# A change to a kernel

A Trainium2 kernel in raw Bass. Each change is traced through the code before it is run; then its result is given, and at the end why.

## The inputs

From the reference program:

~~~python
kernel_name = 'mk_dlrm_tower_d1_rec_r8_5e5980'
~~~

The reference program's inputs, by name, type and shape:

~~~text
r_dense_features: float32 [2048, 128]
ids: int32 [2048, 26]
tbl_0: float32 [1000, 128]
tbl_1: float32 [1250, 128]
tbl_2: float32 [12500, 128]
tbl_3: float32 [125000, 128]
tbl_4: float32 [1000, 128]
tbl_5: float32 [1000, 128]
tbl_6: float32 [12500, 128]
tbl_7: float32 [1250, 128]
tbl_8: float32 [1000, 128]
tbl_9: float32 [12500, 128]
tbl_10: float32 [12500, 128]
tbl_11: float32 [12500, 128]
tbl_12: float32 [1250, 128]
tbl_13: float32 [1000, 128]
tbl_14: float32 [12500, 128]
tbl_15: float32 [1250, 128]
tbl_16: float32 [12500, 128]
tbl_17: float32 [1000, 128]
tbl_18: float32 [12500, 128]
tbl_19: float32 [1250, 128]
tbl_20: float32 [1250, 128]
tbl_21: float32 [1250, 128]
tbl_22: float32 [1250, 128]
tbl_23: float32 [1000, 128]
tbl_24: float32 [1250, 128]
tbl_25: float32 [1000, 128]
W_top1: float32 [607, 512]
b_top1: float32 [512]
W_top2: float32 [512, 256]
b_top2: float32 [256]
W_top3: float32 [256, 1]
~~~

## The kernel

This version passes the check below. Lines that stand in the diff are not repeated here, as marked.

~~~python
from contextlib import ExitStack
import concourse.bass as bass
from concourse import mybir
P = 128
ALU = mybir.AluOpType
# ... lines 6 to 18 stand in the diff
    H1, H2 = w1.shape[1], w2.shape[1]
    M1, M2 = H1 // P, H2 // P
    PAIRS = N * (N - 1) // 2
    R = 2 * P
    ROUNDS = B // R
    assert D == P and B % (2 * R) == 0 and w1.shape[0] == 2 * D + PAIRS and N == VECTORS
    PASSES = ROUNDS // 2
    Q = 4
    UNITS = 2
    QS = P // (UNITS * Q)
    COLS = 15
    JG = -(-COLS // Q)
    count = [min(JG, COLS - g * JG) for g in range(Q)]
# ... lines 32 to 38 stand in the diff
    SLOT = 64
    assert QS * SLOT == 2 * 512 and PAIR <= SLOT
    NR = N - len(SPREAD)
    groups = [list(range(a, min(a + 4, NR))) for a in range(0, NR, 4)]
    NG = len(groups)
    X = len(SPREAD)
    V = tables[SPREAD[0] - 1].shape[0]
    KP = 125
    KH = 4
# ... lines 48 to 59 stand in the diff
        def ps(name, shape):
            return ctx.enter_context(nc.psum_tensor(name, shape, F32))
# ... lines 62 to 102 stand in the diff
        def split_count(n):
            return PIECES.index(n) + 1
        def piece(n, hi):
            if n < X:
                return (t_hi if hi else t_lo)[0:KP, T0[n]:T0[n + 1]].rearrange("p t d -> p (t d)")
            a, b = W_PIECES[n - X]
# ... lines 109 to 135 stand in the diff
        pads_zero = sem("pads_zero")
        dense_w_in = sem("dense_w_in")
        mlp_w_in = sem("mlp_w_in")
        dense_w_sum = sem("dense_w_sum")
        x_hi_made = sem("x_hi_made")
        x_lo_made = sem("x_lo_made")
        idx_in = [sem(f"idx_in{v}") for v in range(4)]
        dense_in = [sem(f"dense_in{u}") for u in range(2)]
        gathered = [[sem(f"gathered{u}_{k}") for k in range(NG)] for u in range(2)]
        tiles_begun = sem("tiles_begun")
        weights_left = sem("weights_left")
        pauses_begun = sem("pauses_begun")
        pauses_made = sem("pauses_made")
# ... lines 149 to 155 stand in the diff
        dots_done = sem("dots_done")
        inter_by_act = sem("inter_by_act")
        inter_by_dve = sem("inter_by_dve")
        quadrants_begun = sem("quadrants_begun")
        h1_done = sem("h1_done")
        relu1_done = sem("relu1_done")
        h2_done = sem("h2_done")
# ... lines 163 to 169 stand in the diff
            return isinstance(i, int)
        def items_made(i, r, k=0):
# ... lines 172 to 181 stand in the diff
                step((i, 1), (i, 0))
                step((i + 1, 0), (i, 1))
            last_step(PASSES - 1)
        block = ctx.enter_context(nc.Block())
        @block.sync
        def _(sp):
            def load_idx(i, v):
                sp.dma_start(idx[v][:], ids[bass.ds(i * (4 * P) + v * P, P), :]).then_inc(idx_in[v], 16)
            def load_dense(i, v):
                u = v % 2
                sp.dma_start(rows[u][:, 0, :], dense[bass.ds(i * (4 * P) + v * P, P), :]).then_inc(dense_in[u], 16)
            def load_table(n):
# ... lines 194 to 201 stand in the diff
                    load_dense(0, n)
                    load_idx(0, n + 1)
            load_idx(0, 3)
# ... lines 205 to 232 stand in the diff
            def pause(i, v, n):
                if static(i) and i == 0 and v == 0 and n == 0:
                    pool.wait_ge(ident_made, 1)
                else:
                    pool.wait_ge(pauses_made, i * (4 * PAUSES) + v * PAUSES + n)
                pool.sem_inc(pauses_begun, 1)
                pool.memset(unread, 0.0).then_inc(pauses_made, 1)
            def gather_tile(i, v, first):
                pool.wait_ge(idx_in[v], i * 16 + 16)
                pool.wait_ge(transposed, i * (4 * NG) + groups_of(v - 1))
                pool.sem_inc(tiles_begun, 1)
                for k, group in enumerate(groups):
                    for s in group:
                        if s == NR - 8 and first and v == 1:
                            pool.wait_ge(lo_made, split_count(DENSE_W))
                            pool.sem_inc(weights_left, 1)
                        if ORDER[s]:
# ... lines 250 to 262 stand in the diff
            pool.memset(ident[:], 1.0).then_inc(ident_set, 1)
            pool.wait_ge(ident_set, 1)
            pool.affine_select(out=ident[:], in_=ident[:], compare_op=ALU.is_equal, fill=0.0, base=0,
                               pattern=[[-1, P]], channel_multiplier=1).then_inc(ident_made, 1)
            for v in range(4):
                gather_tile(0, v, True)
            with pool.Fori(0, PASSES - 1) as i:
                for v in range(4):
                    gather_tile(i + 1, v, False)
        @block.tensor
        def _(pe):
            def transpose_rows(i, v, ks):
                u = v % 2
                for k in ks:
                    group = groups[k]
                    kk = v * NG + k
                    n_gathers = len([s for s in group if ORDER[s]])
                    pe.wait_ge(gathered[u][k], i * (32 * n_gathers) + (v // 2 + 1) * 16 * n_gathers)
                    if k == 0:
                        pe.wait_ge(dense_in[u], i * 32 + (v // 2 + 1) * 16)
                    freed = vecs_by_dve if kk % 2 else vecs_by_act
                    pe.wait_ge(freed, i * (2 * NG) + kk // 2 + 1)
# ... lines 285 to 291 stand in the diff
                    end = (v + 1) * NG
                    pe.wait_ge(vecs_by_act, i * (2 * NG) + (end + 1) // 2 + 1)
                    pe.wait_ge(vecs_by_dve, i * (2 * NG) + end // 2 + 1)
                    if v % 2 == 0:
                        pe.wait_ge(fetched, items_made(i, v // 2))
# ... lines 297 to 345 stand in the diff
                        pe.wait_ge(relu1_done, i * (2 * M1) + r * M1 + m - 1)
                    for at in range(3 * (JG + 1)):
                        if at < 2 * (JG + 1):
                            jj, w, x = at // 2, (w_hi, w_lo)[at % 2], x_hi
# ... lines 350 to 356 stand in the diff
            def layer2(i, r, m):
                if m == 0:
                    pe.wait_ge(mlp_w_in, 64)
                    pe.wait_ge(relu1_done, i * (2 * M1) + (r + 1) * M1)
                for k in range(M1):
                    last = pe.matmul(mlp_ps[m], w2_sb[:, k, m * P:(m + 1) * P], h1_sb[:, k, :],
                                     start=(k == 0), stop=(k == M1 - 1))
                last.then_inc(h2_done, 1)
            def layer3(i, r):
                pe.wait_ge(relu2_done, i * (2 * M2) + (r + 1) * M2)
                for k in range(M2):
                    last = pe.matmul(mlp_ps[0][0:1], w3_sb[:, k:k + 1], h2_sb[:, k, :],
# ... lines 369 to 423 stand in the diff
                transpose_rows(i, 2, range(NG))
                layer1(i, 0, 0)
                dots(i, 2, 0)
                layer1(i, 0, 1, 2)
                dots(i, 2, 1)
                transpose_rows(i, 3, (0, 1))
                layer1(i, 0, 3)
                transpose_rows(i, 3, (2,))
                layer2(i, 0, 0)
                layer2(i, 0, 1)
                transpose_rows(i, 3, (3, 4))
                dots(i, 3, 0)
                layer3(i, 0)
                dots(i, 3, 1)
                layer1(i, 1, *range(M1))
                layer2(i, 1, 0)
                layer2(i, 1, 1)
                layer3(i, 1)
            passes(pe, step, last_step)
        def copy_vecs(eng, copy, i, v, k, done):
            kk = v * NG + k
            a, n = groups[k][0], len(groups[k])
            eng.wait_ge(transposed, i * (4 * NG) + groups_of(0) + kk + 1)
            copy(vecs[v // 2][:, v % 2, :, a:a + n],
                 vec_ps[kk % 2][:, 0:n * P].rearrange("p (f b) -> p b f", f=n)).then_inc(done, 1)
        def products_of(q, a, n):
            o = q % 2 * N
            return dots_ps[q * 32:q * 32 + N, :, o + a:o + a + n].rearrange("p s j -> p j s")
        def inter_of(u, q, g, a, n):
            return inter[g * 32:g * 32 + N, a:a + n, u * (Q * QS) + q * QS:u * (Q * QS) + (q + 1) * QS]
        def in_turn(x):
# ... lines 455 to 467 stand in the diff
                if n == DENSE_W:
                    act.wait_ge(dense_w_sum, 1)
                nc.scalar.copy(piece(n, True), staged_piece(n)).then_inc(hi_made, 1)
            def take_vectors(i, v, *ks):
                for k in ks:
# ... lines 473 to 492 stand in the diff
                        act.wait_ge(mlp_w_in, 64)
                    act.wait_ge(h1_done, i * (2 * M1) + r * M1 + m + 1)
                    nc.scalar.activation(h1_sb[:, m, :], mlp_ps[m % 2], ACT.Relu,
                                         bias=b1_sb[:, m:m + 1]).then_inc(relu1_done, 1)
            def rectify2(i, r, *ms):
                for m in ms:
                    act.wait_ge(h2_done, i * (2 * M2) + r * M2 + M2)
                    nc.scalar.activation(h2_sb[:, m, :], mlp_ps[m], ACT.Relu,
                                         bias=b2_sb[:, m:m + 1]).then_inc(relu2_done, 1)
            def step(now, prev):
                i, r = now
# ... lines 504 to 552 stand in the diff
                take_products(i, 2, 0)
                rectify1(i, 0, 1, 2)
                take_products(i, 2, 1)
                take_vectors(i, 3, 1)
                rectify1(i, 0, 3)
                split_input(i, 2)
                rectify2(i, 0, 0, 1)
                take_vectors(i, 3, 3)
                take_products(i, 3, 0)
                take_products(i, 3, 1)
                split_input(i, 3)
                rectify1(i, 1, *range(M1))
                rectify2(i, 1, 0, 1)
# ... lines 566 to 598 stand in the diff
                dve.tensor_tensor(piece(n, False), staged_piece(n), piece(n, True).bitcast(F32),
                                  ALU.subtract).then_inc(lo_made, 1)
            def make_mask():
                dve.wait_ge(mask_begun, 1)
                dve.tensor_copy(mask_f, mask_i).then_inc(mask_steps, 1)
                dve.wait_ge(mask_steps, 1)
                for g in range(Q):
                    mine = slice(g * 32, (g + 1) * 32)
                    dve.tensor_scalar(mask_f[mine], mask_f[mine], -float(g * (32 + JG) + SECOND // 2), None,
                                      ALU.add).then_inc(mask_steps, 1)
                dve.wait_ge(mask_steps, Q + 1)
                dve.tensor_tensor(mask_f, mask_f, mask_f, ALU.mult).then_inc(mask_steps, 1)
                dve.wait_ge(mask_steps, Q + 2)
                dve.tensor_scalar(mask[:], mask_f, 40.0, None, ALU.is_gt).then_inc(mask_steps, 1)
                dve.wait_ge(mask_steps, Q + 3)
                dve.memset(inter[:], 0.0).then_inc(pads_zero, 1)
                dve.memset(vecs[0][:, :, :, N:], 0.0).then_inc(pads_zero, 1)
            def sum_dense_weights():
                dve.wait_ge(dense_w_in, 16)
                dve.wait_ge(staged[DENSE_W], 16)
                dense_part = staged_piece(DENSE_W)
                dve.tensor_tensor(dense_part, dense_part, w_dense2, ALU.add).then_inc(dense_w_sum, 1)
            def take_vectors(i, v, *ks):
                for k in ks:
                    assert (v * NG + k) % 2 == 1
# ... lines 624 to 630 stand in the diff
                        dve.copy_predicated(
                            inter_of(u, q, g, a, n),
# ... lines 633 to 676 stand in the diff
                else:
                    split(LAST_W)
# ... lines 679 to 691 stand in the diff
                take_vectors(i, 2, 1, 3)
                merge_products(i, 2, 0)
                merge_products(i, 2, 1)
                take_vectors(i, 3, 0, 2)
                split_input(i, 2)
                take_vectors(i, 3, 4)
                merge_products(i, 3, 0)
                keep_y(i, 0)
                merge_products(i, 3, 1)
                split_input(i, 3)
                keep_y(i, 1)
            passes(dve, step, last_step)
TABLES = [f"tbl_{f}" for f in range(26)]
INPUTS = ["r_dense_features", "ids", *TABLES, "W_top1", "b_top1", "W_top2", "b_top2", "W_top3"]
def columns_of_pairs():
    pairs = {}
    for c in range(15):
        for i in range(VECTORS):
            if 0 < (i - c) % VECTORS <= 13:
                pairs[i, c] = c
            elif 1 <= c <= 12 and i != c + 14:
                pairs[i, c] = c + 14
    assert len({frozenset(p) for p in ((i, j) for (i, _), j in pairs.items())}) == len(pairs) == 351
    return pairs
def lay_out_w1(w1):
    import numpy as np
    n, d = VECTORS, 128
    laid = np.zeros((128, 5, w1.shape[1]), w1.dtype)
    for (i, c), j in columns_of_pairs().items():
        g, jj = divmod(c, 4)
        a, b = sorted((ORDER[i], ORDER[j]))
        laid[32 * g + i, jj] = w1[d + a * n - a * (a + 1) // 2 + b - a - 1]
    laid[:, 4] = w1[:d]
    return laid.reshape(128, -1)
def kernel(**inputs):
    import numpy as np
    import concourse.bacc as bacc
    from concourse.bass_utils import run_bass_kernel_spmd
# ... lines 730 to 743 stand in the diff
~~~

## The check

Each version is built for the chip and then run in the instruction-level simulator with its race detector on. The run must end, and the outputs must be finite and agree with the reference within bounds. A version can fail by a data race, a semaphore race, a deadlock, NaN or inf, wrong values, a read of memory that it has not written, or a refusal by the build. The simulator fills memory that was never written with NaN and refuses most reads of bytes that still belong to an earlier tile.

## Change 1, to the kernel above

~~~diff
--- before.py
+++ after.py
@@ -6,13 +6,12 @@
 ACT = mybir.ActivationFunctionType
 F32 = mybir.dt.float32
 I32 = mybir.dt.int32
-F16 = mybir.dt.float16
 U32 = mybir.dt.uint32
 F32R = mybir.dt.float32r
 VECTORS = 27
 SPREAD = (1, 5, 6, 9, 14, 18, 24, 26, 2)
 ORDER = [f for f in range(VECTORS) if f not in SPREAD] + list(SPREAD)
-def dlrm_tower(nc, dense, ids, ids_spread_rows, tables, w1, w1_laid, b1, w2, b2, w3, out):
+def dlrm_tower(nc, dense, ids, ids_by_item, tables, w1, w1_laid, b1, w2, b2, w3, out):
     B, D = dense.shape
     F = len(tables)
     N = F + 1
@@ -32,7 +31,7 @@
     SECOND = 14
     merged = [(max(1, g * JG), min(12, g * JG + JG - 1) - max(1, g * JG) + 1) for g in range(Q)]
     PER_UNIT = Q * Q
-    NA, ND = UNITS * PER_UNIT + 1, UNITS * PER_UNIT
+    NA = ND = UNITS * PER_UNIT
     U = UNITS * 2
     NP = 32
     PAIR = 2 * N
@@ -48,12 +47,13 @@
     KT = [tables[f - 1].shape[0] // KP for f in SPREAD]
     T0 = [sum(KT[:n]) for n in range(X + 1)]
     LONG, SHORT = max(KT), min(KT)
-    assert all(tables[f - 1].shape[0] == KP * KT[n] and KT[n] in (LONG, SHORT) for n, f in enumerate(SPREAD))
-    assert KP * LONG <= 2048
-    halves = [-(-kt // KH) for kt in KT]
-    H0 = [sum(halves[:n]) for n in range(X + 1)]
+    assert all(tables[f - 1].shape[0] == KP * KT[n] for n, f in enumerate(SPREAD))
+    PARTS = [{8: ((0, 4), (4, 4)), 10: ((0, 3), (3, 3), (6, 2), (8, 2))}[kt] for kt in KT]
+    H0 = [sum(len(p) for p in PARTS[:n]) for n in range(X + 1)]
     H = H0[X]
-    assert X == 9 and NG == 5 and halves == [2] * 8 + [3]
+    RING = 4
+    NB = 3
+    assert X == 9 and NG == 5 and H % RING == 0 and X % NB == 0
     with ExitStack() as ctx:
         def sb(name, shape, dt=F32):
             return ctx.enter_context(nc.sbuf_tensor(name, shape, dt))
@@ -62,41 +62,37 @@
         def sem(name):
             return ctx.enter_context(nc.semaphore(name))
         ident = sb("ident", [P, P])
-        idx = [sb(f"idx{v}", [P, F], I32) for v in range(4)]
+        idx_sb = sb("idx_sb", [P, 4, NR - 1], I32)
+        idx = [idx_sb[:, v] for v in range(4)]
         rows = [sb(f"rows{u}", [P, NR, D]) for u in range(2)]
         vecs = [sb(f"vecs{s}", [P, 2, P, NP]) for s in range(2)]
-        inter = sb("inter", [P, JG + 1, P])
+        inter = sb("inter", [P, JG, P])
         x_hi = sb("x_hi", [P, JG + 1, R], F32R)
         x_lo = sb("x_lo", [P, JG + 1, R], F32R)
         w_hi = sb("w_hi", [P, JG + 1, H1], F32R)
         w_lo = sb("w_lo", [P, JG + 1, H1], F32R)
         w2_sb = sb("w2_sb", [P, M1, H2])
-        w3_sb = sb("w3_sb", [P, M2])
-        b1_sb = sb("b1_sb", [P, M1])
-        b2_sb = sb("b2_sb", [P, M2])
+        small = sb("small", [P, M1 + 2 * M2])
+        b1_sb, b2_sb, w3_sb = small[:, 0:M1], small[:, M1:M1 + M2], small[:, M1 + M2:]
         h1_sb = sb("h1_sb", [P, M1, R])
         h2_sb = h1_sb[:, 0:M2, :]
         w_dense1 = rows[1][:, NR - 8:NR - 4, :].rearrange("p s d -> p (s d)")
         w_dense2 = rows[1][:, NR - 4:NR, :].rearrange("p s d -> p (s d)")
         assert H1 == 4 * D
-        ids_wide = sb("ids_wide", [P, 2 * B], F16)
-        ids_i = ids_wide[32:32 + X].bitcast(I32)
-        y_sb = ids_wide[32:33].bitcast(F32)
-        ids_t = ids_wide[0:X, 0:B + R]
-        pick = ids_wide[0:X, B + R:B + R + X * P].rearrange("p (k q) -> p k q", q=P)
-        unread = ids_wide[64:P, 0:8 * P].bitcast(F32)
-        pick_f = vecs[0][:].rearrange("p t b n -> p (t b n)")[0:X, 0:X * P].rearrange("p (k q) -> p k q", q=P)
+        ids_sb = sb("ids_sb", [P, NB, R], I32)
+        y_wide = sb("y_wide", [P, 2 * R])
+        y_sb = y_wide[0:1].rearrange("p (r n) -> p r n", r=2)
+        unread = y_wide[64:P]
         row_of_i = [inter[:, n, 0:kt].bitcast(I32) for n, kt in enumerate((LONG, SHORT))]
         mask_i = inter[:, 2, 0:JG].bitcast(I32)
         mask_f = inter[:, 3, 0:JG]
-        row_of = {kt: sb(f"row_of{kt}", [P, kt]) for kt in (LONG, SHORT)}
         t_hi = sb("t_hi", [P, T0[X], D], F32R)
         t_lo = sb("t_lo", [P, T0[X], D], F32R)
         mask = sb("mask", [P, JG], I32)
-        onehot = [[sb(f"onehot{b}_{h}", [P, KH, R], F32R) for h in range(2)] for b in range(2)]
+        onehot = [sb(f"onehot{n}", [P, KH, R], F32R) for n in range(RING)]
         W_PIECES = ((0, 2), (4, 5), (2, 4))
         FIRST_W, DENSE_W, LAST_W = range(X, X + 3)
-        PIECES = [0, 1, 2, 3, 4, 5, DENSE_W, 6, 7, 8, FIRST_W, LAST_W]
+        PIECES = [0, 1, 2, 3, 4, 5, DENSE_W, *range(6, X), FIRST_W, LAST_W]
         N_PIECES = X + len(W_PIECES)
         SIZE = SHORT * D
         assert 8 * SIZE <= 2 * P * NP and SIZE == 2 * H1 == M1 * R and sorted(PIECES) == list(range(N_PIECES))
@@ -109,27 +105,24 @@
             return (w_hi if hi else w_lo)[:, a:b, :].rearrange("p j n -> p (j n)")
         def staged_piece(n):
             if n < X:
-                at = n % 8 * SIZE
+                at = (n if n < 8 else (n - 8) * 2) * SIZE
                 return vecs[1][:].rearrange("p t b n -> p (t b n)")[0:KP, at:at + KT[n] * D]
             if n == DENSE_W:
                 return w_dense1
             return h1_sb[:].rearrange("p m r -> p (m r)")
         vec_ps = [ps(f"vec_ps{k}", [P, 512]) for k in range(2)]
         dots_ps = ps("dots_ps", [P, QS, SLOT])
-        ids_ps = ps("ids_ps", [P, 512])[:, 0:R]
+        row_ps = ps("row_ps", [P, 512])
+        row_of = {LONG: row_ps[:, 0:LONG], SHORT: row_ps[:, LONG:LONG + SHORT]}
         fetch_ps = ps("fetch_ps", [P, 512])[:, 0:R]
         mlp_ps = [ps(f"mlp_ps{m}", [P, 512])[:, 0:R] for m in range(2)]
         ident_set = sem("ident_set")
         ident_made = sem("ident_made")
-        picks_zero = sem("picks_zero")
-        picks_made = sem("picks_made")
-        picks_cast = sem("picks_cast")
         rows_counted = sem("rows_counted")
         rows_cast = sem("rows_cast")
+        ids_in = [sem(f"ids_in{n}") for n in range(NB)]
         mask_begun = sem("mask_begun")
         mask_steps = sem("mask_steps")
-        ids_in = sem("ids_in")
-        ids_cast = sem("ids_cast")
         staged = [sem(f"staged{n}") for n in range(N_PIECES)]
         hi_made = sem("hi_made")
         lo_made = sem("lo_made")
@@ -149,7 +142,6 @@
         transposed = sem("transposed")
         vecs_by_act = sem("vecs_by_act")
         vecs_by_dve = sem("vecs_by_dve")
-        ids_spread = sem("ids_spread")
         compared = sem("compared")
         onehot_used = sem("onehot_used")
         fetched = sem("fetched")
@@ -163,7 +155,8 @@
         relu2_done = sem("relu2_done")
         y_done = sem("y_done")
         y_kept = sem("y_kept")
-        out_written = sem("out_written")
+        y_free = sem("y_free")
+        out_written = [sem(f"out_written{r}") for r in range(2)]
         def groups_of(tiles):
             return (tiles + 2) * NG
         def static(i):
@@ -172,10 +165,10 @@
             return i * (2 * X) + (r + 1) * X + k
         def halves_made(i, r, k=0):
             return i * (2 * H) + (r + 1) * H + H0[k]
-        def buffer(k, h):
-            return onehot[(k + h // 2) % 2][h % 2]
-        def blocks_of(k, h):
-            return range(h * KH, min(h * KH + KH, KT[k]))
+        def part_buffer(k, h):
+            return onehot[(H0[k] + h) % RING]
+        def ids_count(i, r, k):
+            return i * (2 * (X // NB) * 16) + ((r + 1) * (X // NB) + k // NB + 1) * 16
         def passes(eng, step, last_step):
             step((0, 0), None)
             with eng.Fori(0, PASSES - 1) as i:
@@ -194,8 +187,17 @@
                 src = tables[SPREAD[n] - 1].rearrange("(p t) d -> p (t d)", t=KT[n])
                 for a, b in ((0, 112), (112, KP)):
                     sp.dma_start(staged_piece(n)[a:b], src[a:b]).then_inc(staged[n], 16)
+            def load_ids(i, r, k):
+                r, k = r + k // X, k % X
+                if not (static(i) and i == 0 and r == -1 and k < NB):
+                    done = halves_made(i, r) + H0[k - NB + 1] if k >= NB else halves_made(i, r) - H + H0[X + k - NB + 1]
+                    sp.wait_ge(compared, done)
+                sp.dma_start(ids_sb[0:KP, k % NB, :],
+                             ids_by_item[k:k + 1, bass.ds((i * 2 + r + 1) * R, R)].to_broadcast([KP, R])).then_inc(
+                    ids_in[k % NB], 16)
             load_idx(0, 0)
-            sp.dma_start(ids_i[:], ids_spread_rows).then_inc(ids_in, 16)
+            for k in range(NB):
+                load_ids(0, -1, k)
             for n in range(8):
                 load_table(n)
                 if n < 2:
@@ -205,28 +207,49 @@
             sp.dma_start(staged_piece(DENSE_W), w1_laid[:, 4 * H1:5 * H1]).then_inc(staged[DENSE_W], 16)
             sp.dma_start(w_dense2, w1[D + PAIRS:2 * D + PAIRS, :]).then_inc(dense_w_in, 16)
             sp.dma_start(staged_piece(FIRST_W), w1_laid[:, 0:2 * H1]).then_inc(staged[FIRST_W], 16)
-            sp.wait_ge(lo_made, split_count(1))
-            load_table(8)
+            for k in range(NB, X + NB):
+                load_ids(0, -1, k)
+                for n in range(8, X):
+                    if k == n - 3:
+                        sp.wait_ge(lo_made, split_count((n - 8) * 2 + 1))
+                        load_table(n)
             with nc.allow_non_contiguous_dma(reason="a few hundred numbers, once"):
-                sp.dma_start(b1_sb[:], b1.rearrange("(m p) -> p m", p=P)).then_inc(mlp_w_in, 16)
-                sp.dma_start(b2_sb[:], b2.rearrange("(m p) -> p m", p=P)).then_inc(mlp_w_in, 16)
-                sp.dma_start(w3_sb[:], w3.rearrange("(m p) o -> p (m o)", p=P)).then_inc(mlp_w_in, 16)
+                sp.dma_start(b1_sb, b1.rearrange("(m p) -> p m", p=P)).then_inc(mlp_w_in, 16)
+                sp.dma_start(b2_sb, b2.rearrange("(m p) -> p m", p=P)).then_inc(mlp_w_in, 16)
+                sp.dma_start(w3_sb, w3.rearrange("(m p) o -> p (m o)", p=P)).then_inc(mlp_w_in, 16)
             sp.dma_start(w2_sb[:], w2.rearrange("(m p) n -> p m n", p=P)).then_inc(mlp_w_in, 16)
             sp.wait_ge(lo_made, split_count(FIRST_W))
             sp.dma_start(staged_piece(LAST_W), w1_laid[:, 2 * H1:4 * H1]).then_inc(staged[LAST_W], 16)
-            def refill(i, v, more):
+            def refill(i, v):
                 sp.wait_ge(transposed, i * (4 * NG) + groups_of(v + 1))
                 load_dense(*((i, v + 2) if v < 2 else (i + 1, v - 2)))
-                if more:
-                    load_idx(i + 1, v)
-            with sp.Fori(0, PASSES - 1) as i:
-                for v in range(4):
-                    refill(i, v, True)
+                load_idx(i + 1, v)
+            def write_y(i, r):
+                sp.wait_ge(y_kept, i * 2 + r + 1)
+                sp.dma_start(out[bass.ds((i * 2 + r) * R, R), :].rearrange("t o -> o t"), y_sb[:, r, :]).then_inc(
+                    out_written[r], 16)
+            def step(now, prev):
+                i, r = now
+                for k in range(NB, X + NB):
+                    load_ids(i, r, k)
+                    if k == 4:
+                        refill(i, r * 2)
+                    if k == 6:
+                        refill(i, r * 2 + 1)
+                if prev:
+                    write_y(*prev)
+            def last_step(i):
+                write_y(i, 0)
+                write_y(i, 1)
+            for r in range(2):
+                sp.sem_inc(out_written[r], 16)
+            passes(sp, step, last_step)
+            for r in range(2):
+                sp.wait_ge(out_written[r], 16 + 16 * PASSES)
+            for n in range(NB):
+                sp.wait_ge(ids_in[n], 16 * (ROUNDS * (X // NB) + 1))
             for v in range(2):
-                refill(PASSES - 1, v, False)
-            sp.wait_ge(y_kept, ROUNDS)
-            sp.dma_start(out.rearrange("t o -> o t"), y_sb[:]).then_inc(out_written, 16)
-            sp.wait_ge(out_written, 16)
+                sp.wait_ge(idx_in[v], 16 * (PASSES + 1))
         @block.gpsimd
         def _(pool):
             PAUSES = NR - 1
@@ -250,13 +273,9 @@
                             f = ORDER[s]
                             nc.gpsimd.indirect_dma_start(
                                 out=rows[v % 2][:, s, :], out_offset=None, in_=tables[f - 1][:, :],
-                                in_offset=bass.IndirectOffsetOnAxis(ap=idx[v][:, f - 1:f].bitcast(U32), axis=0),
+                                in_offset=bass.IndirectOffsetOnAxis(ap=idx[v][:, s - 1:s].bitcast(U32), axis=0),
                             ).then_inc(gathered[v % 2][k], 16)
                             pause(i, v, s - 1)
-            pool.memset(pick_f[:], 0.0).then_inc(picks_zero, 1)
-            pool.wait_ge(picks_zero, 1)
-            pool.affine_select(out=pick_f[:], in_=pick_f[:], compare_op=ALU.not_equal, fill=1.0, base=0,
-                               pattern=[[-1, X], [0, P]], channel_multiplier=1).then_inc(picks_made, 1)
             for n, kt in enumerate((LONG, SHORT)):
                 pool.iota(row_of_i[n], pattern=[[1, kt]], base=0, channel_multiplier=kt).then_inc(rows_counted, 1)
             pool.iota(mask_i, pattern=[[-1, JG]], base=0, channel_multiplier=1).then_inc(mask_begun, 1)
@@ -285,7 +304,7 @@
                     for n, s in enumerate(group):
                         last = pe.transpose(vec_ps[kk % 2][:, n * P:(n + 1) * P], rows[u][:, s, :], ident[:])
                     last.then_inc(transposed, 1)
-            def dots(i, v, u, spread=None):
+            def dots(i, v, u):
                 vs = vecs[v // 2][:, v % 2]
                 first = static(i) and i == 0 and v == 0
                 if u == 0:
@@ -297,49 +316,33 @@
                     if first:
                         pe.wait_ge(pads_zero, 2)
                 if not (first and u == 0):
-                    pe.wait_ge(inter_by_act, i * (4 * NA) + v * NA + u * (1 + PER_UNIT))
+                    pe.wait_ge(inter_by_act, i * (4 * NA) + v * NA + u * PER_UNIT)
                     pe.wait_ge(inter_by_dve, i * (4 * ND) + v * ND + u * PER_UNIT)
                 for h in range(2):
-                    if h and spread:
-                        pe.wait_ge(compared, spread[2])
                     for n in range(QS):
                         b = u * UNITS * 2 * QS + h * 2 * QS + n * 2
                         last = pe.matmul(dots_ps[h * 64:h * 64 + 64, n, 0:PAIR],
                                          vs[:, b:b + 2, :].rearrange("p b f -> p (b f)"), vs[:, b:b + 2, 0:N],
                                          start=True, stop=True)
-                        if h and spread and n == 0:
-                            spread_ids(*spread[:2])
                     last.then_inc(dots_done, 1)
-            def spread_ids(round_, k):
-                pe.matmul(ids_ps, pick[:, k, :], ids_t[:, bass.ds(round_ * R, R)],
-                          start=True, stop=True).then_inc(ids_spread, 1)
-            def fetch(k, items, halves_before, spread=None):
-                for h in range(halves[k]):
-                    pe.wait_ge(compared, halves_before + h + 1)
-                    if h == 0:
-                        if not (static(items) and items == 0):
-                            pe.wait_ge(fetched, items)
-                    if h == halves[k] - 1 and spread:
-                        pe.wait_ge(compared, spread[2])
-                    for n, t in enumerate(blocks_of(k, h)):
+            def fetch(i, r, k):
+                items, before = items_made(i, r, k), halves_made(i, r, k)
+                for h, (a, n) in enumerate(PARTS[k]):
+                    pe.wait_ge(compared, before + h + 1)
+                    if h == 0 and not (static(items) and items == 0):
+                        pe.wait_ge(fetched, items)
+                    for t in range(a, a + n):
                         for part in (t_hi, t_lo):
-                            last = pe.matmul(fetch_ps, part[0:KP, T0[k] + t, :], buffer(k, h)[0:KP, n, :],
+                            last = pe.matmul(fetch_ps, part[0:KP, T0[k] + t, :], part_buffer(k, h)[0:KP, t - a, :],
                                              start=(t == 0 and part is t_hi),
                                              stop=(t == KT[k] - 1 and part is t_lo))
-                            if spread and h == halves[k] - 1 and n == 0 and part is t_hi:
-                                spread_ids(*spread[:2])
                     last.then_inc(onehot_used, 1)
-            def spread_of(i, r, k):
-                return i * 2 + r + 1 + k // X, k % X, halves_made(i, r + k // X, k % X)
-            def fetch_item(i, r, k):
-                spread = {0: 1, 1: 3, 3: 4, 4: 6, 6: 8, 8: 9}
-                fetch(k, items_made(i, r, k), halves_made(i, r, k), spread_of(i, r, spread[k]) if k in spread else None)
             def layer1(i, r, *ms):
-                tiles = i * 4 + (r + 1) * 2
+                parts = i * 8 + (r + 1) * 4
                 for m in ms:
                     if m == 0:
                         pe.wait_ge(lo_made, N_PIECES)
-                        pe.wait_ge(x_hi_made, tiles)
+                        pe.wait_ge(x_hi_made, parts)
                         if not (static(i) and i == 0 and r == 0):
                             pe.wait_ge(y_kept, i * 2 + r)
                     elif m >= 2:
@@ -350,7 +353,7 @@
                         else:
                             jj, w, x = at - 2 * (JG + 1), w_hi, x_lo
                             if m == 0 and jj == 0:
-                                pe.wait_ge(x_lo_made, tiles)
+                                pe.wait_ge(x_lo_made, parts)
                         last = pe.matmul(mlp_ps[m % 2], w[:, jj, m * P:(m + 1) * P], x[:, jj, :],
                                          start=(at == 0), stop=(at == 3 * (JG + 1) - 1))
                     last.then_inc(h1_done, 1)
@@ -369,55 +372,49 @@
                                      start=(k == 0), stop=(k == M2 - 1))
                 last.then_inc(y_done, 1)
             pe.sem_inc(transposed, groups_of(0))
-            pe.wait_ge(picks_cast, 1)
-            pe.wait_ge(ids_cast, 1)
-            spread_ids(0, 0)
             def step(now, prev):
                 i, r = now
                 v = r * 2
                 if prev:
                     transpose_rows(i, v, (0, 1))
-                    fetch_item(i, r, 0)
+                    fetch(i, r, 0)
                     transpose_rows(i, v, (2, 3, 4))
                     layer1(*prev, 0)
                 else:
                     for k in range(X):
-                        pe.wait_ge(compared, H0[k + 1])
-                        if k == X - 1:
-                            pe.wait_ge(ids_cast, 2)
-                        spread_ids((k + 1) // X, (k + 1) % X)
                         pe.wait_ge(lo_made, split_count(k))
-                        fetch(k, k, H0[k])
+                        fetch(0, -1, k)
                         if k == 4:
                             pe.wait_ge(ident_made, 1)
-                        if k >= 4:
+                        if 4 <= k < 9:
                             transpose_rows(i, v, (k - 4,))
-                    fetch_item(i, r, 0)
-                dots(i, v, 0, spread_of(i, r, 2))
-                fetch_item(i, r, 1)
+                    fetch(i, r, 0)
+                dots(i, v, 0)
+                fetch(i, r, 1)
                 if prev:
                     layer1(*prev, 1)
                     layer1(*prev, 2)
                 else:
                     transpose_rows(i, v + 1, (0, 1))
-                fetch_item(i, r, 2)
+                fetch(i, r, 2)
                 dots(i, v, 1)
                 if prev:
                     transpose_rows(i, v + 1, (0, 1))
+                if prev:
                     layer1(*prev, 3)
                 transpose_rows(i, v + 1, (2, 3, 4))
-                fetch_item(i, r, 3)
-                dots(i, v + 1, 0, spread_of(i, r, 5))
-                fetch_item(i, r, 4)
+                fetch(i, r, 3)
+                dots(i, v + 1, 0)
+                fetch(i, r, 4)
                 if prev:
                     layer2(*prev, 0)
-                fetch_item(i, r, 5)
-                dots(i, v + 1, 1, spread_of(i, r, 7))
-                fetch_item(i, r, 6)
+                fetch(i, r, 5)
+                dots(i, v + 1, 1)
+                fetch(i, r, 6)
                 if prev:
                     layer2(*prev, 1)
-                fetch_item(i, r, 7)
-                fetch_item(i, r, 8)
+                fetch(i, r, 7)
+                fetch(i, r, 8)
                 if prev:
                     layer3(*prev)
             def last_step(i):
@@ -455,13 +452,11 @@
             return x.rearrange("p (h s two) -> p h two s", two=2, s=QS)
         @block.scalar
         def _(act):
-            def copy_fetched(slot, k, halves_used):
-                act.wait_ge(onehot_used, halves_used)
-                nc.scalar.copy(vecs[slot][:, :, :, NR + k],
-                               fetch_ps.rearrange("p (t b) -> p t b", t=2)).then_inc(fetched, 1)
-            def copy_items(i, r, *ks):
+            def copy_fetched(i, r, *ks):
                 for k in ks:
-                    copy_fetched((r + 1) % 2, k, halves_made(i, r, k) + halves[k])
+                    act.wait_ge(onehot_used, halves_made(i, r, k) + len(PARTS[k]))
+                    nc.scalar.copy(vecs[(r + 1) % 2][:, :, :, NR + k],
+                                   fetch_ps.rearrange("p (t b) -> p t b", t=2)).then_inc(fetched, 1)
             act.sem_inc(vecs_by_act, 1)
             def split(n):
                 act.wait_ge(staged[n], 32 if n < X else 16)
@@ -473,20 +468,20 @@
                     assert (v * NG + k) % 2 == 0
                     copy_vecs(act, nc.scalar.copy, i, v, k, vecs_by_act)
             def take_products(i, v, u):
-                if u == 0:
-                    if not (static(i) and i == 0 and v == 0):
-                        act.wait_ge(x_lo_made, i * 4 + v)
-                    nc.scalar.copy(inter[:, JG, :].rearrange("p (h two s) -> p h two s", two=2, s=QS),
-                                   in_turn(vecs[v // 2][:, v % 2, :, 0])).then_inc(inter_by_act, 1)
+                if u == 0 and not (static(i) and i == 0 and v == 0):
+                    act.wait_ge(x_lo_made, i * 8 + v * 2)
                 for q in range(Q):
                     act.wait_ge(dots_done, i * (8 * UNITS) + v * 2 * UNITS + u * 2 + q // 2 + 1)
                     for g in range(Q):
                         nc.scalar.copy(inter_of(u, q, g, 0, count[g]),
                                        products_of(q, g * JG, count[g])).then_inc(inter_by_act, 1)
             def split_input(i, v):
+                mine = slice((v % 2) * P, (v % 2 + 1) * P)
+                nc.scalar.copy(x_hi[:, JG, mine].rearrange("p (h two s) -> p h two s", two=2, s=QS),
+                               in_turn(vecs[v // 2][:, v % 2, :, 0])).then_inc(x_hi_made, 1)
                 act.wait_ge(inter_by_act, i * (4 * NA) + (v + 1) * NA)
                 act.wait_ge(inter_by_dve, i * (4 * ND) + (v + 1) * ND)
-                nc.scalar.copy(x_hi[:, :, (v % 2) * P:(v % 2 + 1) * P], inter[:]).then_inc(x_hi_made, 1)
+                nc.scalar.copy(x_hi[:, 0:JG, mine], inter[:]).then_inc(x_hi_made, 1)
             def rectify1(i, r, *ms):
                 for m in ms:
                     if m == 0:
@@ -504,49 +499,48 @@
                 v = r * 2
                 if prev:
                     take_vectors(i, v, 0)
-                    copy_items(i, r, 0)
+                    copy_fetched(i, r, 0)
                     take_vectors(i, v, 2, 4)
                     rectify1(*prev, 0)
                 else:
                     for n in range(2):
                         split(n)
                     for n in range(X):
-                        copy_fetched(0, n, H0[n + 1])
+                        copy_fetched(0, -1, n)
                         if n + 2 < X:
                             if n + 2 == 6:
                                 split(DENSE_W)
                             split(n + 2)
-                        if n in (4, 6):
+                        if n in (4, 6, 8):
                             take_vectors(i, v, n - 4)
-                    take_vectors(i, v, 4)
                     split(FIRST_W)
-                    copy_items(i, r, 0)
+                    copy_fetched(i, r, 0)
                     act.wait_ge(pads_zero, 1)
                 take_products(i, v, 0)
-                copy_items(i, r, 1)
+                copy_fetched(i, r, 1)
                 if prev:
                     rectify1(*prev, 1, 2)
                 else:
                     take_vectors(i, v + 1, 1)
-                copy_items(i, r, 2)
+                copy_fetched(i, r, 2)
                 take_products(i, v, 1)
                 if prev:
                     take_vectors(i, v + 1, 1)
-                    rectify1(*prev, 3)
                 else:
                     split(LAST_W)
+                if prev:
+                    rectify1(*prev, 3)
                 split_input(i, v)
                 take_vectors(i, v + 1, 3)
-                copy_items(i, r, 3)
+                copy_fetched(i, r, 3)
                 take_products(i, v + 1, 0)
-                copy_items(i, r, 4)
-                copy_items(i, r, 5)
+                copy_fetched(i, r, 4, 5)
                 take_products(i, v + 1, 1)
-                copy_items(i, r, 6)
+                copy_fetched(i, r, 6)
                 if prev:
                     rectify2(*prev, 0, 1)
                 split_input(i, v + 1)
-                copy_items(i, r, 7, 8)
+                copy_fetched(i, r, 7, 8)
             def last_step(i):
                 take_vectors(i, 2, 0, 2, 4)
                 rectify1(i, 0, 0)
@@ -566,33 +560,23 @@
             passes(act, step, last_step)
         @block.vector
         def _(dve):
-            def compare(k, items, halves_before):
-                kt = KT[k]
-                for h in range(halves[k]):
+            def compare(i, r, k, first=0, last=None):
+                r, k = r + k // X, k % X
+                before = halves_made(i, r, k)
+                for h, (a, n) in list(enumerate(PARTS[k]))[first:last]:
                     if h == 0:
-                        dve.wait_ge(ids_spread, items + 1)
-                    if h == 2:
-                        dve.wait_ge(onehot_used, halves_before - 1)
-                    elif not (static(items) and items < 2):
-                        dve.wait_ge(onehot_used, halves_before + h - (2 if k == 0 or (k, h) == (1, 0) else 3))
-                    n = len(blocks_of(k, h))
+                        dve.wait_ge(ids_in[k % NB], ids_count(i, r, k))
+                    if not (static(before) and before + h < RING):
+                        dve.wait_ge(onehot_used, before + h - RING + 1)
                     dve.tensor_tensor(
-                        buffer(k, h)[0:KP, 0:n],
-                        ids_ps[0:KP].rearrange("p (o r) -> p o r", o=1).to_broadcast([KP, n, R]),
-                        row_of[kt][0:KP, h * KH:h * KH + n].rearrange("p (t o) -> p t o", o=1).to_broadcast([KP, n, R]),
+                        part_buffer(k, h)[0:KP, 0:n],
+                        ids_sb[0:KP, k % NB, :].rearrange("p (o r) -> p o r", o=1).to_broadcast([KP, n, R]),
+                        row_of[KT[k]][0:KP, a:a + n].rearrange("p (t o) -> p t o", o=1).to_broadcast([KP, n, R]),
                         ALU.is_equal).then_inc(compared, 1)
-            def compare_items(i, r, *ks):
-                for k in ks:
-                    compare(k % X, items_made(i, r, k), halves_made(i, r + k // X, k % X))
             dve.sem_inc(vecs_by_dve, 1)
             dve.wait_ge(rows_counted, 2)
             for n, kt in enumerate((LONG, SHORT)):
-                dve.tensor_copy(row_of[kt][:], row_of_i[n]).then_inc(rows_cast, 1)
-            dve.wait_ge(picks_made, 1)
-            dve.tensor_copy(pick, pick_f).then_inc(picks_cast, 1)
-            dve.memset(ids_t[:, B:], 0.0)
-            dve.wait_ge(ids_in, 16)
-            dve.tensor_copy(ids_t[:, 0:R], ids_i[:, 0:R]).then_inc(ids_cast, 1)
+                dve.tensor_copy(row_of[kt], row_of_i[n]).then_inc(rows_cast, 1)
             dve.wait_ge(rows_cast, 2)
             def split(n):
                 dve.wait_ge(hi_made, split_count(n))
@@ -624,7 +608,7 @@
                     copy_vecs(dve, dve.tensor_copy, i, v, k, vecs_by_dve)
             def merge_products(i, v, u):
                 for q in range(Q):
-                    dve.wait_ge(inter_by_act, i * (4 * NA) + v * NA + 1 + u * PER_UNIT + (q + 1) * Q)
+                    dve.wait_ge(inter_by_act, i * (4 * NA) + v * NA + u * PER_UNIT + (q + 1) * Q)
                     dve.sem_inc(quadrants_begun, 1)
                     for g, (c, n) in enumerate(merged):
                         a = c - g * JG
@@ -633,44 +617,51 @@
                             mask[g * 32:g * 32 + N, a:a + n].rearrange("p (j s) -> p j s", s=1).to_broadcast([N, n, QS]),
                             products_of(q, c + SECOND, n)).then_inc(inter_by_dve, 1)
             def split_input(i, v):
-                dve.wait_ge(x_hi_made, i * 4 + v + 1)
                 mine = slice((v % 2) * P, (v % 2 + 1) * P)
-                dve.tensor_tensor(x_lo[:, :, mine], inter[:], x_hi[:, :, mine].bitcast(F32),
+                dve.wait_ge(x_hi_made, i * 8 + v * 2 + 1)
+                turned = [x[:, JG, mine].rearrange("p (h two s) -> p h two s", two=2, s=QS) for x in (x_hi, x_lo)]
+                dve.tensor_tensor(turned[1], in_turn(vecs[v // 2][:, v % 2, :, 0]), turned[0].bitcast(F32),
+                                  ALU.subtract).then_inc(x_lo_made, 1)
+                dve.wait_ge(x_hi_made, i * 8 + v * 2 + 2)
+                dve.tensor_tensor(x_lo[:, 0:JG, mine], inter[:], x_hi[:, 0:JG, mine].bitcast(F32),
                                   ALU.subtract).then_inc(x_lo_made, 1)
             def keep_y(i, r):
                 dve.wait_ge(y_done, i * 2 + r + 1)
-                dve.tensor_copy(in_turn(y_sb[:, bass.ds((i * 2 + r) * R, R)]),
+                dve.wait_ge(out_written[r], i * 16 + 16)
+                dve.sem_inc(y_free, 1)
+                dve.tensor_copy(in_turn(y_sb[:, r, :]),
                                 mlp_ps[0][0:1].rearrange("p (h two s) -> p h two s", two=2, s=QS)).then_inc(y_kept, 1)
             def step(now, prev):
                 i, r = now
                 v = r * 2
                 if prev:
                     take_vectors(i, v, 1, 3)
-                    compare_items(i, r, 1, 2)
+                    compare(i, r, 1)
+                    compare(i, r, 2)
                 else:
-                    compare(0, 0, 0)
+                    compare(0, -1, 0)
                     make_mask()
-                    dve.tensor_copy(ids_t[:, R:B], ids_i[:, R:B]).then_inc(ids_cast, 1)
                     for k in range(X):
                         if k == 5:
                             sum_dense_weights()
                         if k == 6:
                             split(DENSE_W)
                         split(k)
+                        compare(0, -1, k, 2)
                         if k + 1 < X:
-                            compare(k + 1, k + 1, H0[k + 1])
-                        if k == 6:
-                            take_vectors(i, v, 1)
+                            compare(0, -1, k + 1, 0, 2)
+                        if k in (6, 8):
+                            take_vectors(i, v, k - 5)
                     dve.wait_ge(lo_made, split_count(X - 1))
                     dve.memset(vecs[1][:, :, :, N:], 0.0)
-                    compare_items(i, r, 0)
-                    take_vectors(i, v, 3)
-                    compare_items(i, r, 1, 2)
+                    compare(i, r, 0)
+                    compare(i, r, 1)
                     split(FIRST_W)
+                    compare(i, r, 2)
                 merge_products(i, v, 0)
                 if not prev:
                     take_vectors(i, v + 1, 0)
-                compare_items(i, r, 3)
+                compare(i, r, 3)
                 merge_products(i, v, 1)
                 if prev:
                     take_vectors(i, v + 1, 0)
@@ -679,13 +670,15 @@
                 take_vectors(i, v + 1, 2)
                 split_input(i, v)
                 take_vectors(i, v + 1, 4)
-                compare_items(i, r, 4, 5)
+                compare(i, r, 4)
+                compare(i, r, 5)
                 merge_products(i, v + 1, 0)
-                compare_items(i, r, 6, 7)
+                compare(i, r, 6)
+                compare(i, r, 7)
                 merge_products(i, v + 1, 1)
-                compare_items(i, r, 8)
+                compare(i, r, 8)
                 split_input(i, v + 1)
-                compare_items(i, r, 9)
+                compare(i, r, 9)
                 if prev:
                     keep_y(*prev)
             def last_step(i):
@@ -730,14 +723,17 @@
     nc = bacc.Bacc("TRN2", target_bir_lowering=False, num_devices=1, dynamic_dma_scratch_size=2048)
     given = {name: np.ascontiguousarray(inputs[name]) for name in INPUTS}
     given["W_top1_laid"] = lay_out_w1(given["W_top1"])
-    given["ids_spread"] = np.ascontiguousarray(given["ids"][:, [f - 1 for f in SPREAD]].T)
+    ids = given["ids"]
+    given["ids"] = np.concatenate([ids, ids[:256]])[:, [f - 1 for f in ORDER[1:VECTORS - len(SPREAD)]]]
+    given["ids_by_item"] = np.concatenate([ids, ids[:256]])[:, [f - 1 for f in SPREAD]].T
+    given = {name: np.ascontiguousarray(a) for name, a in given.items()}
     arrays, aps = {}, {}
     for name, a in given.items():
         arrays[f"in_{name}"] = a
         aps[name] = nc.dram_tensor(f"in_{name}", a.shape, mybir.dt.from_np(a.dtype), kind="ExternalInput").ap()
     batch = aps["r_dense_features"].shape[0]
     out = nc.dram_tensor("out", (batch, 1), F32, kind="ExternalOutput").ap()
-    dlrm_tower(nc, aps["r_dense_features"], aps["ids"], aps["ids_spread"], [aps[t] for t in TABLES], aps["W_top1"],
+    dlrm_tower(nc, aps["r_dense_features"], aps["ids"], aps["ids_by_item"], [aps[t] for t in TABLES], aps["W_top1"],
                aps["W_top1_laid"], aps["b_top1"], aps["W_top2"], aps["b_top2"], aps["W_top3"], out)
     r = run_bass_kernel_spmd(nc, [arrays], core_ids=[0])
     return r.results[0]["out"]
~~~

### Trace

1. The hunks in order.
- Header: `F16` goes and `ids_by_item` replaces `ids_spread_rows`. `NA = ND = 32`. `PARTS`, `H0`, `RING = 4` and `NB = 3` replace `halves`.
- Buffers: `idx_sb` holds 17 columns; `inter` shrinks to JG rows; `small`, `ids_sb`, `y_wide` and a four-slot `onehot` are new; `ids_wide` goes.
- Staging and PSUM: the offset of table 8; `row_ps` replaces `ids_ps`.
- Semaphores: `ids_in[3]`, `out_written[2]` and `y_free` are added; the pick and spread semaphores go.
- SP: `load_ids`, a `refill` that always loads, `write_y` per round.
- Pool: index column `s - 1`; the pick block goes.
- PE: `spread_ids` goes; `fetch` runs over PARTS.
- ACT and DVE: new `split_input`, `compare` and `keep_y`, reordered first step.
- Host: ids are padded by 256 rows and permuted.

2. Shapes. The old `halves == [2] * 8 + [3]` with `SIZE == 2 * H1 == 1024` gives SHORT = 8 and LONG in 9..12, in the ninth table only. PARTS accepts 8 and 10; the passing `halves` fits 10. Then H = 8*2 + 4 = 20, and `H % RING == 0` and `X % NB == 0` hold. Parts have at most 4 blocks, which equals KH.

3. Space, with H2 = 256 as the two `mlp_ps` tiles imply. In bytes per partition: ident 512, idx 272, rows 18432, vecs 65536, inter 2048, x 10240, w 20480, w2 4096, small 32, h1 4096, ids_sb 3072, y_wide 2048, tables 75776, mask 16, onehot 16384. The total is 223040. The 224 KiB of the Trainium skill's SBUF page less the 2048 of `dynamic_dma_scratch_size` leaves 227328. PSUM: 2 + 2 + 1 + 1 + 2 = 8 banks. Both fit.

4. Is the new compare legal? It reads `ids_sb` (int32, SBUF) and `row_of` (F32, PSUM) and writes F32R in SBUF. The Trainium skill's PSUM page allows one tensor input from PSUM on VectorE. `dve.tensor_copy(row_of[kt], row_of_i[n])` writes 4-byte elements there, and `dve.wait_ge(rows_cast, 2)` precedes the first compare. Integers convert to fp32 exactly at this size. Only DVE touches that bank.

5. Are `ids_sb` slots overwritten early? `load_ids(0, -1, 3)` waits for `compared` >= H0[1] = 2, which is item 0 done. Call k = 9 becomes round 1, item 0, and waits for 20 - 20 + H0[7] = 14: item 6, the last user of slot 0. Call k = 11 waits for H0[9] = 20. In the middle, i adds 40 per pass. `ids_count` gives 16, 32, 48 for items 0, 3, 6 of slot 0, then 64 in the next round. Each DMA starts only after the previous slot user has compared, so no two share a count.

6. Last trip: step (PASSES-1, 0) loads round ROUNDS-1, then items 0..2 of round ROUNDS at column B. The host's padding is exactly 256 columns. Loads per slot: 3*ROUNDS + 1, equal to the closing wait. `load_idx(PASSES, 0)` and `(PASSES, 1)` read rows B..B+255, also padded, giving PASSES + 1 loads for v = 0, 1. In bounds.

7. Onehot ring: part p uses slot p % 4 and waits `onehot_used` >= p - 3, so part p - 4 is consumed. Parts 0..3 skip the wait. In the first step item 8 puts parts 16, 17 before `split(8)` and 18, 19 after it; the latter need 15 and 16, which is item 7 fetched. PE fetches item 7 before needing table 8. That closes.

8. Does the start deadlock? SP at k = 5 waits for `compared` >= 6 and `lo_made` >= 2, then loads table 8 over staging slots 0 and 1, both split by then. DVE reaches `split(8)` afterwards. `compare(0, 0, 0)` and `(0, 0, 1)` need SP calls 9 and 10, which wait for 14 and 16. `split(FIRST_W)` follows, and only then does SP need `lo_made` 11 before its steps. `compare(0, 0, 2)` uses call 11, issued earlier. `compare(0, 0, 3)` needs SP step (0, 0), reached once FIRST_W is split. No cycle.

9. Transposes in the first step: groups 0..4 run at k = 4..8. Group 2 needs `vecs_by_act` 2, from ACT's take at n = 4; group 3 needs `vecs_by_dve` 2, from DVE's take at k = 6; group 4 needs ACT 3, from n = 6. ACT's and DVE's later takes bring the counts to 4 and 3, what `dots(0, 0, 0)` awaits.

10. Steady step: compare 5 needs item 3 fetched, which PE does after transposes 2..4; those need DVE takes issued before compare 4. Compare 7 needs fetch 5, which follows `layer2(prev, 0)` and ACT copy 4. Compare 8's last part needs fetch 7, which needs ACT copy 6 only. Compare 9 needs two parts of fetch 8, hence copy 7, after ACT's `split_input(v + 1)`; that waits for the second `merge_products`, already issued ahead of compare 8. SP's `refill` at k = 6 waits for the tile v + 1 transposes, which need no compare beyond 3. No cycle.

11. Is the dense column safe, now read late from `vecs`? ACT reads it after `take_products`, whose `dots_done` wait implies both engines' copies. DVE reads it after `x_hi_made` >= i*8 + v*2 + 1. The next write to that slot comes two rounds later. For v = 0 ACT writes, after its `x_lo_made` wait in the next round; for v = 1 DVE writes, after its own `x_hi_made` wait. `x_hi` row JG is rewritten only after `rectify1(*prev, 3)`, whose `h1_done` wait shows layer 1 finished.

12. Counts: two increments per tile give `parts` = i*8 + (r+1)*4 for layer 1 and i*8 + v*2 for `take_products`. With NA = 32, the u = 1 wait of v*32 + 16 is one unit. The merge wait without the old `1 +` agrees. `inter` is zeroed under `pads_zero`, which ACT waits for; JG = 4 rows still hold the four scratch views at 0..3.

13. Output: `out_written[r]` starts at 16 by `sem_inc`; `keep_y(i, r)` waits for i*16 + 16, so write i - 1 has landed. `write_y` waits for i*2 + r + 1. Its `load_ids` calls precede it and need compare 8 of the same step, ahead of `keep_y`. The end wait 16 + 16*PASSES matches. The Trainium skill's DMA rules say a DMA semaphore must be 0 at first DMA use; here it is 16. The arithmetic still demands a full DMA count each time and only one DMA is in flight, but whether the builder objects cannot be read from the code. `y_free` has no waiter.

14. Gather: host columns follow `ORDER[1:18]`, and `s - 1` selects them. `unread` is partitions 64..127 of `y_wide`, apart from y's partition 0. `idx[v]` is refilled after its tile is transposed, hence after its gathers.

15. No fault is certain on any schedule. The riskiest new access is the DMA into `ids_sb`, closed by `sp.wait_ge(compared, done)`; the residual doubt is the pre-incremented `out_written`. The forecast is a pass.

Verdict before the run: it passes the check (chance of passing: 80 in 100).

### Result

The version passed the check. It also gave the right result on a Trainium2 chip.

## Why change 1 passed

A near version failed with a semaphore race:

~~~text
SemaphoreRace: The program ends on core 0 but no engine of the core is ordered after these semaphore increments. Wait for each on core 0 before the program ends (a plain Pool drain also waits for Pool's own DMAs):
  semaphore $105 ids_in1: SP (I-373) (incremented it to 400)
  semaphore $106 ids_in2: SP (I-381) (incremented it to 400)
  semaphore $130 idx_in1: SP (I-339) (incremented it to 80)
~~~

From that version to this one:

~~~diff
--- before.py
+++ after.py
@@ -247,4 +247,8 @@
             for r in range(2):
                 sp.wait_ge(out_written[r], 16 + 16 * PASSES)
+            for n in range(NB):
+                sp.wait_ge(ids_in[n], 16 * (ROUNDS * (X // NB) + 1))
+            for v in range(2):
+                sp.wait_ge(idx_in[v], 16 * (PASSES + 1))
         @block.gpsimd
         def _(pool):
~~~

The change adds `load_ids`, which runs three items ahead, and drops the `more` flag from `refill`, so the last transfers fetch data that no output uses. In `step` for (PASSES-1, 0), `load_ids` calls k = 9, 10, 11 fetch the padded round, and both `refill` calls run `load_idx(i + 1, v)`. This is where it could most easily have broken: the program could end with those increments unobserved.

The near version lacks only the `ids_in` and `idx_in` waits at SP's end. Its message states the rule: every DMA's increment must be ordered before an engine at the program's end. The 400 is 16 * (8 * 3 + 1), so ROUNDS is 8 and PASSES 4; the 80 is 16 * (4 + 1). The added waits ask for exactly these values.

`ids_in0` is not named because DVE's last `compare(i, r, 9)` waits for 400. `idx_in0` also reaches 80 and Pool waits only for 64; why the message does not name it cannot be settled from the printed code. The `write_y` transfers, issued later and awaited by SP, did not cover `idx_in1`.

`idx_in[2]` and `idx_in[3]` end at 64, which Pool's last `gather_tile` awaits. The old code skipped the tail loads with `refill(PASSES - 1, v, False)`.

The trace in hindsight. Step 6 decided it: it found the unused tail loads and matched their counts to the closing waits, 400 and 80 for ROUNDS 8 and PASSES 4. It tested them for bounds and totals and did not say that ending without those waits is itself a race, so the real risk was closed only in part; step 15 named the `ids_sb` overwrite as riskiest instead. The recount gives the same 223040 bytes, 8 banks and H = 20. Step 2 inferred the table heights from the old `halves`. Step 13's open doubt is settled: `out_written` starting at 16 through `sem_inc` passed in the simulator, and the chip run gave the right result.

To carry over. When a change makes a loop prefetch one round past the end, list the DMAs whose data nobody consumes and check that some engine waits for each one's final semaphore value before the program ends.
